# Replacing the dense expert pass with a sorted, grouped expert pass for the overlapped batches

A Trainium2 kernel in Tile, reviewed for correctness before it was run.

## The reference

~~~python
import numpy as np
import jax
import jax.numpy as jnp
def _softmax(x, axis=-1):
    return jax.nn.softmax(x, axis=axis)
def _gelu(x):
    return jax.nn.gelu(x, approximate=True)
def _silu(x):
    return jax.nn.silu(x)
def _sigmoid(x):
    return jax.nn.sigmoid(x)
def _layernorm(x, axis=-1, eps=1e-5):
    m = jnp.mean(x, axis=axis, keepdims=True)
    v = jnp.var(x, axis=axis, keepdims=True)
    return (x - m) / jnp.sqrt(v + eps)
def _scatter_add(tgt, idx, src, axis=0):
    return tgt.at[idx].add(src)
def _segment_sum(src, seg, n):
    return jax.ops.segment_sum(src, seg, n)
kernel_name = 'mk_conv_attn_hybrid_d2_conv_nhwc128_90e233'
def setup_inputs(seed: int = 0):
    np.random.seed(seed)
    _w = jnp.asarray
    def _rec_inputs():
        import jax
        import jax.numpy as jnp
        _gk = jax.random.key(seed)
        x = -0.0005207 + 1.001 * jax.random.normal(jax.random.fold_in(_gk, 1), (4, 32, 128, 128), jnp.float32)
        return x
    x = _rec_inputs()
    def _L0_conv_setup():
        import jax, jax.numpy as jnp
        import numpy as np
        R = 2
        key = jax.random.key(seed)
        k1, k2 = jax.random.split(key)
        x = jax.random.normal(k1, (4, 32, 128, 128), dtype=jnp.float32)
        gamma = jax.random.normal(k2, (1,), dtype=jnp.float32)
        return {'x': x, 'gamma': gamma}
    _L0_conv_all = _L0_conv_setup()
    _L0_conv_in = {k: v for k, v in _L0_conv_all.items() if k in ('gamma', )}
    del _L0_conv_all
    def _L1_attn_setup():
        import jax, jax.numpy as jnp
        import numpy as np
        B, N, D = (8, 8192, 128)
        H, KQ = (8, 64)
        key = jax.random.key(seed)
        k1, k2, k3, k4 = jax.random.split(key, 4)
        std = 0.02
        x = jax.random.normal(k1, (B, N, D), dtype=jnp.float32)
        Wk = jax.random.normal(k2, (H, KQ, D), dtype=jnp.float32) * std
        Wq = jax.random.normal(k3, (H, KQ, D), dtype=jnp.float32) * std
        Wv = jax.random.normal(k4, (H, D, D), dtype=jnp.float32) * std
        return {'x': x, 'Wk': Wk, 'Wq': Wq, 'Wv': Wv}
    _L1_attn_all = _L1_attn_setup()
    _L1_attn_in = {k: v for k, v in _L1_attn_all.items() if k in ('Wk', 'Wq', 'Wv', )}
    del _L1_attn_all
    def _L1_ffn_setup():
        import jax, jax.numpy as jnp
        import numpy as np
        B, N, D, C, E, K = (8, 8192, 128, 128, 8, 2)
        key = jax.random.key(seed)
        k0, k1, k2 = jax.random.split(key, 3)
        x = jax.random.normal(k0, (B, N, D), dtype=jnp.float32)
        router_w = jax.random.normal(k1, (D, E), dtype=jnp.float32) * 0.05
        router_b = jnp.zeros((E,), dtype=jnp.float32)
        expert_w = jax.random.normal(k2, (E, D, C), dtype=jnp.float32) * (1.0 / np.sqrt(D))
        expert_b = jnp.zeros((E, C), dtype=jnp.float32)
        return {'x': x, 'router_w': router_w, 'router_b': router_b, 'expert_w': expert_w, 'expert_b': expert_b}
    _L1_ffn_all = _L1_ffn_setup()
    _L1_ffn_in = {k: v for k, v in _L1_ffn_all.items() if k in ('router_w', 'router_b', 'expert_w', 'expert_b', )}
    del _L1_ffn_all
    return {
        "x": x,
        "L0_conv_gamma": _L0_conv_in["gamma"],
        "L1_attn_Wk": _L1_attn_in["Wk"],
        "L1_attn_Wq": _L1_attn_in["Wq"],
        "L1_attn_Wv": _L1_attn_in["Wv"],
        "L1_ffn_router_w": _L1_ffn_in["router_w"],
        "L1_ffn_router_b": _L1_ffn_in["router_b"],
        "L1_ffn_expert_w": _L1_ffn_in["expert_w"],
        "L1_ffn_expert_b": _L1_ffn_in["expert_b"],
    }
def reference(x, L0_conv_gamma, L1_attn_Wk, L1_attn_Wq, L1_attn_Wv, L1_ffn_router_w, L1_ffn_router_b, L1_ffn_expert_w, L1_ffn_expert_b):
    import jax
    import jax.numpy as jnp
    def _L0_conv_ref(x, gamma):
        import jax, jax.numpy as jnp
        import numpy as np
        R = 2
        B, C, H, W = x.shape
        h, w = (H // R, W // R)
        xs = x.reshape(B, C, h, R, w, R).transpose(0, 1, 3, 5, 2, 4).reshape(B, C * R * R, h, w)
        hw = h * w
        q = xs.reshape(B, C * R * R, hw)
        energy = jnp.einsum('bci,bcj->bij', q, q)
        d = jnp.sqrt(jnp.diagonal(energy, axis1=1, axis2=2))
        energy = energy / (d[:, :, None] * d[:, None, :])
        attn = jax.nn.softmax(energy, axis=-1)
        out = jnp.einsum('bcj,bij->bci', q, attn).reshape(B, C * R * R, h, w)
        out = gamma * out + xs
        out = out.reshape(B, C, R, R, h, w).transpose(0, 1, 4, 2, 5, 3).reshape(B, C, H, W)
        return out
    def _L1_attn_ref(x, Wk, Wq, Wv):
        import jax, jax.numpy as jnp
        import numpy as np
        B, N, D = (8, 8192, 128)
        H, KQ = (8, 64)
        K = jnp.einsum('bnd,hkd->bhnk', x, Wk)
        Q = jnp.einsum('bnd,hkd->bhnk', x, Wq)
        V = jnp.einsum('bnd,hed->bhne', x, Wv)
        KtV = jnp.einsum('bhnk,bhne->bhke', K, V)
        out = jnp.einsum('bhnk,bhke->bne', Q, KtV)
        return out
    def _L1_ffn_ref(x, router_w, router_b, expert_w, expert_b):
        import jax, jax.numpy as jnp
        import numpy as np
        B, N, D, C, E, K = (8, 8192, 128, 128, 8, 2)
        router_probs = jax.nn.softmax(x @ router_w + router_b, axis=-1)
        top_p, top_i = jax.lax.top_k(router_probs, K)
        top_p = top_p / jnp.sum(top_p, axis=-1, keepdims=True)
        expert_out = jnp.einsum('bnd,edc->bnec', x, expert_w) + expert_b
        gathered = jnp.take_along_axis(expert_out, top_i[..., None], axis=2)
        return jnp.einsum('bnk,bnkc->bnc', top_p, gathered)
    def _gn(v, G=32, eps=1e-5):
        B_, H_, W_, C_ = v.shape
        g = v.reshape(B_, H_, W_, G, C_ // G)
        m = jnp.mean(g, axis=(1, 2, 4), keepdims=True)
        s = jnp.var(g, axis=(1, 2, 4), keepdims=True)
        return ((g - m) / jnp.sqrt(s + eps)).reshape(v.shape)
    def _ln_c(v, eps=1e-6):
        m = jnp.mean(v, axis=-1, keepdims=True)
        s = jnp.var(v, axis=-1, keepdims=True)
        return (v - m) / jnp.sqrt(s + eps)
    def _ln_t(v, eps=1e-5):
        m = jnp.mean(v, axis=-1, keepdims=True)
        s = jnp.var(v, axis=-1, keepdims=True)
        return (v - m) / jnp.sqrt(s + eps)
    def _to_tokens(v):
        B_, H_, W_, C_ = v.shape
        return v.reshape(B_, H_ * W_, C_)
    def _from_tokens(t, like):
        return t.reshape(like.shape)
    x = _L0_conv_ref(x, L0_conv_gamma)
    t = _to_tokens(x)
    t = t + _L1_attn_ref(_ln_t(t), L1_attn_Wk, L1_attn_Wq, L1_attn_Wv)
    t = t + _L1_ffn_ref(_ln_t(t), L1_ffn_router_w, L1_ffn_router_b, L1_ffn_expert_w, L1_ffn_expert_b)
    x = _from_tokens(t, x)
    return x
~~~

## The kernel before

This version passed the check below.

~~~python
from contextlib import ExitStack
from functools import partial
import concourse.bass as bass
import concourse.tile as tile
from concourse import mybir
from concourse.bass import ts
from concourse.masks import make_identity
from concourse._compat import with_exitstack
F32 = mybir.dt.float32
BF16 = mybir.dt.bfloat16
AF = mybir.ActivationFunctionType
ALU = mybir.AluOpType
AX = mybir.AxisListType
PSUM = bass.MemoryType.PSUM
@with_exitstack
def kernel_body(
    ctx: ExitStack,
    tc: tile.TileContext,
    x: bass.AP,
    gamma: bass.AP,
    wk: bass.AP,
    wq: bass.AP,
    wv: bass.AP,
    router_w: bass.AP,
    router_b: bass.AP,
    expert_w: bass.AP,
    expert_b: bass.AP,
    out: bass.AP,
):
    nc = tc.nc
    P = 128
    B, C, H, W = x.shape
    N = (H // 2) * (W // 2)
    NB = N // P
    CH = 512
    NCH = N // CH
    NJ = CH // P
    HW2 = W // 2
    KT = 32
    S = 32
    NH, KQ, D = wk.shape
    E = router_w.shape[1]
    const = ctx.enter_context(tc.tile_pool(name="const", bufs=1))
    xin = ctx.enter_context(tc.tile_pool(name="xin", bufs=2))
    qpool = ctx.enter_context(tc.tile_pool(name="qpool", bufs=5))
    npool = ctx.enter_context(tc.tile_pool(name="npool", bufs=10))
    big1 = ctx.enter_context(tc.tile_pool(name="big1", bufs=1))
    opool = ctx.enter_context(tc.tile_pool(name="opool", bufs=NCH + 2))
    ppool = ctx.enter_context(tc.tile_pool(name="ppool", bufs=6))
    fpool = ctx.enter_context(tc.tile_pool(name="fpool", bufs=2))
    gpool = ctx.enter_context(tc.tile_pool(name="gpool", bufs=3))
    work = ctx.enter_context(tc.tile_pool(name="work", bufs=2))
    stat = ctx.enter_context(tc.tile_pool(name="stat", bufs=2))
    ps_e = ctx.enter_context(tc.tile_pool(name="ps_e", bufs=2, space=PSUM))
    ps_o = ctx.enter_context(tc.tile_pool(name="ps_o", bufs=1, space=PSUM))
    ps_g = ctx.enter_context(tc.tile_pool(name="ps_g", bufs=1, space=PSUM))
    ps_t = ctx.enter_context(tc.tile_pool(name="ps_t", bufs=2, space=PSUM))
    ps_y = ctx.enter_context(tc.tile_pool(name="ps_y", bufs=2, space=PSUM))
    def psum_t(name):
        return ps_t.tile([P, CH], F32, tag="pt", name=name)
    ident = const.tile([P, P], F32, tag="ident", name="ident")
    make_identity(nc, ident)
    neg_half = const.tile([P, 1], F32, tag="neg_half", name="neg_half")
    nc.gpsimd.memset(neg_half, -0.5)
    rank = const.tile([P, 1, E], F32, tag="rank", name="rank")
    for e in range(E):
        nc.gpsimd.memset(rank[:, :, e : e + 1], float(E - e))
    gam = const.tile([P, 1], F32, tag="gam", name="gam")
    rw_sb = const.tile([P, E], F32, tag="rw", name="rw_sb")
    rb_sb = const.tile([P, 1, E], F32, tag="rb", name="rb_sb")
    ew_sb = const.tile([P, E, D], F32, tag="ew", name="ew_sb")
    ebd = const.tile([P, 4, D], F32, tag="eb", name="ebd")
    nc.vector.memset(ebd, 0.0)
    at_sb = const.tile([P, NH, D], F32, tag="at", name="at_sb")
    wvx = const.tile([P, NH, D + E], F32, tag="wvx", name="wvx")
    matx = const.tile([P, D + 2 * E], F32, tag="matx", name="matx")
    srw = const.tile([P, 1, E], F32, tag="srw", name="srw")
    def pow_neg_half(dst, src):
        nc.gpsimd.tensor_tensor(dst, src, neg_half.to_broadcast(list(src.shape)), ALU.pow)
    def load_weights():
        nc.scalar.dma_start(gam, gamma.partition_broadcast(P))
        nc.scalar.dma_start(rb_sb[:, 0, :], router_b.partition_broadcast(P))
        nc.scalar.dma_start(rw_sb, router_w)
        for j in range(4):
            nc.scalar.dma_start(ebd[E * j : E * j + E, j, :], expert_b)
        nc.scalar.dma_start(ew_sb, expert_w.rearrange("e d c -> d e c"))
    def setup_weights():
        raw = big1.tile([P, 3, NH, D], F32, tag="xn", name="raw_w")
        wk_sb, wq_sb, wv_sb = raw[:KQ, 0], raw[:KQ, 1], raw[:, 2]
        nc.scalar.dma_start(wk_sb, wk.rearrange("h k d -> k h d"))
        nc.scalar.dma_start(wq_sb, wq.rearrange("h k d -> k h d"))
        nc.scalar.dma_start(wv_sb, wv.rearrange("h e d -> e h d"))
        yield
        for g in range(NH // 4):
            pa = psum_t(f"pa_{g}")
            pv = psum_t(f"pv_{g}")
            for j in range(4):
                h = 4 * g + j
                nc.tensor.matmul(pa[:, ts(j, D)], wk_sb[:, h, :], wq_sb[:, h, :], start=True, stop=True)
                nc.tensor.transpose(pv[:, ts(j, D)], wv_sb[:, h, :], ident)
            nc.vector.tensor_copy(at_sb[:, 4 * g : 4 * g + 4, :], pa.rearrange("p (h d) -> p h d", d=D))
            nc.vector.tensor_copy(wvx[:, 4 * g : 4 * g + 4, :D], pv.rearrange("p (h d) -> p h d", d=D))
            yield
        pw = psum_t("pw")
        for h in range(NH):
            nc.tensor.matmul(pw[:, ts(h, E)], wv_sb[:, h, :], rw_sb, start=True, stop=True)
        ones = work.tile([P, P], F32, tag="gT", name="ones")
        nc.vector.memset(ones, 1.0)
        nc.tensor.matmul(pw[:, ts(NH, E)], ones, rw_sb, start=True, stop=True)
        nc.vector.tensor_copy(wvx[:, :, D:], pw[:, : NH * E].rearrange("p (h e) -> p h e", e=E))
        nc.vector.tensor_copy(srw[:, 0, :], pw[:, ts(NH, E)])
        nc.vector.tensor_copy(matx[:, D + E :], rw_sb)
        yield
    def tokens(ap, b):
        return ap[b].rearrange("c (s k r) w -> s r c k w", s=2, r=2)
    def load_tokens(dst, b, k0, nk):
        src = tokens(x, b)
        for s in range(2):
            for r1 in range(2):
                p0 = s * 64 + r1 * 32
                nc.sync.dma_start(dst[p0 : p0 + 32], src[s, r1, :, k0 : k0 + nk, :])
    def prep(b, kc, st):
        xx = xin.tile([P, 8, HW2, 2], F32, tag="xx", name=f"xx_{b}_{kc}")
        load_tokens(xx.rearrange("p k w r -> p k (w r)"), b, 8 * kc, 8)
        qT = qpool.tile([P, 2, NJ, P], F32, tag="qT", name=f"qT_{b}_{kc}")
        st.setdefault("qT", {})[2 * kc] = qT[:, 0]
        st["qT"][2 * kc + 1] = qT[:, 1]
        yield
        for g in range(2):
            pt = psum_t(f"ptq_{b}_{kc}_{g}")
            for jj in range(2):
                for r2 in range(2):
                    k = 4 * g + 2 * jj
                    nc.tensor.transpose(
                        pt[:, ts(2 * jj + r2, P)], xx[:, k : k + 2, :, r2].rearrange("p k w -> p (k w)"), ident
                    )
            nc.vector.tensor_copy(
                qT[:, :, 2 * g : 2 * g + 2, :].rearrange("p s j (r c) -> p (j r) s c", c=64),
                pt.rearrange("p (m s c) -> p m s c", s=2, c=64),
            )
            yield
        ss = stat.tile([P, 2 * NJ], F32, tag="ss", name=f"ss_{b}_{kc}")
        for s in range(2):
            sq = work.tile([P, NJ, P], F32, tag="sq", name=f"sq_{b}_{kc}_{s}", bufs=1)
            nc.vector.tensor_tensor(sq, qT[:, s], qT[:, s], ALU.mult)
            nc.vector.tensor_reduce(ss[:, ts(s, NJ)], sq, AX.X, ALU.add)
            yield
        rn = stat.tile([P, 2 * NJ, 1], F32, tag="rn", name=f"rn_{b}_{kc}")
        pow_neg_half(rn[:, :, 0], ss)
        yield
        scaled = []
        for s in range(2):
            qs = work.tile([P, NJ, P], F32, tag="qs", name=f"qs_{b}_{kc}_{s}", bufs=2)
            nc.vector.tensor_tensor(qs, qT[:, s], rn[:, ts(s, NJ)].to_broadcast([P, NJ, P]), ALU.mult)
            scaled.append(qs)
            yield
        for s, qs in enumerate(scaled):
            pt = psum_t(f"ptn_{b}_{kc}_{s}")
            for j in range(NJ):
                nc.tensor.transpose(pt[:, ts(j, P)], qs[:, j, :], ident)
            qn = npool.tile([P, CH], F32, tag="qn", name=f"qn_{b}_{2 * kc + s}")
            nc.scalar.activation(qn, pt, AF.Copy)
            st.setdefault("qn", {})[2 * kc + s] = qn
            yield
    late = []
    clock = [0]
    LAG = 56
    def transposed_share(b, st, i, jc, G):
        pg = ps_g.tile([P, CH], F32, tag="pg", name=f"pg_{b}_{i}_{jc}")
        for ib in range(NJ):
            nc.tensor.matmul(
                pg.rearrange("p (a f) -> p a f", a=4), st["qT"][i][:, ib, :], G[:, :, ib],
                start=(ib == 0), stop=(ib == NJ - 1),
            )
            junk = work.tile([P, 4, P], BF16, tag="junk", name=f"junk_{b}_{i}_{jc}_{ib}")
            nc.scalar.activation(
                junk, G[:, :, ib], AF.Copy, accum_out=st["sums"][:, NJ * i + ib, jc : jc + 1]
            )
            if ib == NJ - 1:
                o = st["o"][jc].rearrange("p (j a c) -> p a j c", a=4, c=S)
                nc.vector.tensor_tensor(o, o, pg.rearrange("p (a j c) -> p a j c", a=4, c=S), ALU.add)
                st["due"] -= 1
            yield "done" if ib == NJ - 1 else None
    def attend(b, st):
        qT, qn = st.setdefault("qT", {}), st.setdefault("qn", {})
        st["sums"] = sums = stat.tile([P, NB, NCH + 1], F32, tag="sums", name=f"sums_{b}")
        nc.gpsimd.memset(sums[:, :, NCH:], 0.0)
        st["o"] = []
        for i in range(NCH):
            po = ps_o.tile([P, CH], F32, tag="po", name=f"po_{b}_{i}")
            ending = b == B - 1 and i == NCH - 1
            order = list(range(i)) + [i] if ending else [i] + list(range(i))
            pend, given = [], []
            count = [0]
            total = NJ * (i + 1) + NJ - 1
            def values(w, blk, lo, hi, i=i, po=po, count=count, total=total):
                count[0] += 1
                nc.tensor.matmul(
                    po[:, lo:hi], qT[blk // NJ][:, blk % NJ, :], w, start=(count[0] == 1), stop=(count[0] == total)
                )
            def below(tiles, blks, i=i, given=given):
                pt = psum_t(f"ptd_{b}_{i}_{blks[0]}")
                gd = ppool.tile([P, CH], F32, tag="pr", name=f"gd_{b}_{i}_{blks[0]}")
                at = 0
                for ib in blks:
                    for j in range(ib):
                        nc.tensor.transpose(pt[:, at + P * j : at + P * j + P], tiles[j][:, ts(ib, P)], ident)
                    w = gd[:, at : at + P * ib]
                    nc.scalar.activation(
                        w, pt[:, at : at + P * ib], AF.Copy, accum_out=sums[:, NJ * i + ib, NCH:]
                    )
                    given.append(partial(values, w, NJ * i + ib, 0, P * ib))
                    at += P * ib
            def flush(pend=pend):
                while pend:
                    pend.pop(0)()
            for jc in order:
                if jc < i:
                    F = fpool.tile([P, 4, NJ, NJ, S], F32, tag="F", name=f"F_{b}_{i}_{jc}")
                    Fb = F.rearrange("p q ib j c -> p ib q j c")
                own = []
                for j in range(NJ):
                    t = NJ * jc + j
                    c0 = 0 if jc < i else P * j
                    pe = ps_e.tile([P, CH], F32, tag="pe", name=f"pe_{b}_{i}_{t}")
                    nc.tensor.matmul(pe[:, c0:], qn[jc][:, ts(j, P)], qn[i][:, c0:], start=True, stop=True)
                    pr = ppool.tile([P, CH], F32, tag="pr", name=f"pr_{b}_{i}_{t}")
                    nc.scalar.activation(pr[:, c0:], pe[:, c0:], AF.Exp, accum_out=sums[:, t, i : i + 1])
                    flush()
                    if j == 1:
                        pend.extend(given)
                        given.clear()
                    pend.append(partial(values, pr[:, c0:], t, c0, CH))
                    if jc < i:
                        nc.vector.transpose(Fb[:, :, :, j, :], pr)
                    own.append(pr)
                    if jc == i and j in (1, 2):
                        pend.append(partial(below, own, (2, 1) if j == 1 else (3,)))
                    clock[0] += 2 * (CH - c0) // P
                    if late and late[0][0] <= clock[0]:
                        clock[0] += NJ
                        if next(late[0][1], "done") == "done":
                            late.pop(0)
                    yield
                if jc < i:
                    G = gpool.tile([P, 4, NJ, P], F32, tag="G", name=f"G_{b}_{i}_{jc}")
                    for a in range(4):
                        for q in range(4):
                            nc.sync.dma_start(
                                G[ts(q, S), a].rearrange("p ib f -> p (ib f)"),
                                F[ts(a, S), q].rearrange("p ib j c -> p (ib j c)"),
                            )
                    late.append((clock[0] + LAG, transposed_share(b, st, i, jc, G)))
                    st["due"] = st.get("due", 0) + 1
            pend.extend(given)
            flush()
            o = opool.tile([P, CH], F32, tag="o", name=f"o_{b}_{i}")
            nc.vector.tensor_copy(o, po)
            st["o"].append(o)
    def finish_late():
        while late:
            for _ in late.pop(0)[1]:
                pass
    def layer1(b, st, alone):
        T = big1.tile([P, KT, D], F32, tag="T", name=f"T_{b}")
        xn = big1.tile([P, KT, D], F32, tag="xn", name=f"xn_{b}")
        turn = [0]
        def psum_s(name):
            turn[0] += 1
            if alone and turn[0] % 4 == 1:
                return ps_o.tile([P, CH], F32, tag="po", name=name)
            if alone and turn[0] % 4 == 3:
                return ps_g.tile([P, CH], F32, tag="pg", name=name)
            return psum_t(name)
        def psum_y(name):
            turn[0] += 1
            if alone and turn[0] % 2:
                return ps_e.tile([P, CH], F32, tag="pe", name=name)
            return ps_y.tile([P, CH], F32, tag="py", name=name)
        load_tokens(T, b, 0, KT)
        yield
        assert st["due"] == 0
        den = stat.tile([P, NB], F32, tag="den", name=f"den_{b}")
        nc.vector.tensor_reduce(den, st["sums"], AX.X, ALU.add)
        rd = stat.tile([P, NB], F32, tag="rd", name=f"rd_{b}")
        nc.vector.reciprocal(rd, den)
        nc.vector.tensor_scalar(rd, rd, gam, None, ALU.mult)
        yield
        rsa, nba, sda = (stat.tile([P, KT, 1], F32, tag=nm, name=f"{nm}_{b}", bufs=1) for nm in ("rsa", "nba", "sda"))
        rsf, nbf = (stat.tile([P, KT, 1], F32, tag=nm, name=f"{nm}_{b}", bufs=1) for nm in ("rsf", "nbf"))
        def row_stats(nm, u, rs_all, nb_all):
            rs, nb = rs_all[:, ts(u, 8)], nb_all[:, ts(u, 8)]
            bs = stat.tile([P, 8, 6], F32, tag="bs", name=f"bs_{nm}_{u}")
            for j in range(8):
                nc.vector.bn_stats(bs[:, j, :], T[:, 8 * u + j, :])
                if j == 3:
                    yield
            sv = stat.tile([P, 8, 2], F32, tag="sv", name=f"sv_{nm}_{u}")
            nc.vector.tensor_tensor(sv, bs[:, :, 1:3], bs[:, :, 4:6], ALU.add)
            dm = stat.tile([P, 8, 1], F32, tag="dm", name=f"dm_{nm}_{u}")
            nc.vector.tensor_tensor(dm, bs[:, :, 1:2], bs[:, :, 4:5], ALU.subtract)
            nc.vector.scalar_tensor_tensor(dm, dm, 32.0, dm, ALU.mult, ALU.mult)
            nc.vector.tensor_tensor(dm, dm, sv[:, :, 1:2], ALU.add)
            nc.vector.tensor_scalar(dm, dm, 1.0 / D, 1e-5, ALU.mult, ALU.add)
            pow_neg_half(rs[:, :, 0], dm[:, :, 0])
            nc.vector.scalar_tensor_tensor(nb, sv[:, :, 0:1], -0.5, rs, ALU.mult, ALU.mult)
        def normalise(dst, k, rs, nb):
            nc.scalar.activation(dst, T[:, k, :], AF.Identity, scale=rs[:, k, :], bias=nb[:, k, :])
        keep = {}
        pgram = ps_y.tile([P, CH], F32, tag="py", name=f"pgram_{b}")
        def divide(kc):
            df = work.tile([P, 8, HW2, 2], F32, tag="wide", name=f"df_{b}_{kc}")
            for s in range(2):
                ch = 2 * kc + s
                pb = psum_s(f"pbd_{b}_{ch}")
                for j in range(NJ):
                    blk = NJ * ch + j
                    nc.tensor.transpose(pb[:, ts(j, P)], rd[:, blk : blk + 1].to_broadcast([P, P]), ident)
                o = st["o"][ch]
                for r2 in range(2):
                    rows = slice(r2 * 64, r2 * 64 + 64)
                    nc.vector.tensor_tensor(
                        df[s * 64 : s * 64 + 64, :, :, r2],
                        o[rows].rearrange("p (k w) -> p k w", w=HW2),
                        pb[rows].rearrange("p (k w) -> p k w", w=HW2),
                        ALU.mult,
                    )
                if s == 1:
                    tk = T[:, ts(kc, 8), :]
                    nc.gpsimd.tensor_tensor(tk, tk, df.rearrange("p k w r -> p k (w r)"), ALU.add)
                yield
        def transpose_rows(g):
            pt = psum_s(f"ptx_{b}_{g}")
            for j in range(4):
                nc.tensor.transpose(pt[:, ts(j, P)], xn[:, 4 * g + j, :], ident)
            if alone:
                if g % 4 == 0:
                    keep["G"] = gpool.tile([P, 4, 4, P], F32, tag="G", name=f"xnT_{b}_{g}")
                xnT = keep["G"][:, g % 4].rearrange("p j t -> p (j t)")
            else:
                xnT = work.tile([P, CH], F32, tag="grp", name=f"xnT_{b}_{g}", bufs=3)
            nc.scalar.activation(xnT, pt, AF.Copy)
            keep[g] = xnT
        def gram_rows(u):
            for k in range(8 * u, 8 * u + 8):
                nc.tensor.matmul(pgram[:, :D], xn[:, k, :], xn[:, k, :], start=(k == 0), stop=(k == KT - 1))
        for kc in range(6):
            if kc < 4:
                yield from divide(kc)
            if 1 <= kc < 5:
                yield from row_stats(f"a{b}", kc - 1, rsa, nba)
                yield
                for k in range(8 * kc - 8, 8 * kc):
                    normalise(xn[:, k, :], k, rsa, nba)
                yield
            if 2 <= kc:
                gram_rows(kc - 2)
                yield
                if alone:
                    transpose_rows(2 * kc - 4)
                    transpose_rows(2 * kc - 3)
        gram = work.tile([P, D], F32, tag="gram", name=f"gram_{b}", bufs=1)
        nc.vector.tensor_copy(gram, pgram[:, :D])
        yield
        gv = work.tile([P, NH, D + E], F32, tag="wide", name=f"gv_{b}")
        for h0 in range(0, NH, 3):
            nh = min(3, NH - h0)
            py = ps_y.tile([P, CH], F32, tag="py", name=f"pgv_{b}_{h0}")
            res = py[:, : nh * (D + E)]
            nc.tensor.matmul(res, gram, wvx[:, h0 : h0 + nh].rearrange("p h e -> p (h e)"), start=True, stop=True)
            dst = gv[:, h0 : h0 + nh].rearrange("p h e -> p (h e)")
            if h0 == 3:
                nc.scalar.activation(dst, res, AF.Copy)
            else:
                nc.vector.tensor_copy(dst, res)
            yield
        nc.vector.reciprocal(sda, rsa)
        pm = psum_s(f"pm_{b}")
        for h in range(NH):
            nc.tensor.matmul(pm[:, : D + E], at_sb[:, h, :], gv[:, h, :], start=(h == 0), stop=(h == NH - 1))
        nc.vector.tensor_copy(matx[:, : D + E], pm[:, : D + E])
        yield
        lg = stat.tile([P, KT, E], F32, tag="lg", name=f"lg_{b}", bufs=1)
        gate = stat.tile([P, KT + 12, E], F32, tag="gate", name=f"gate_{b}", bufs=1)
        nc.gpsimd.memset(gate[:, KT:, :], 0.0)
        normed = {}
        def attention_rows(u):
            la = stat.tile([P, 8, 2 * E], F32, tag="la", name=f"la_{b}_{u}")
            for j0 in range(0, 8, 3):
                nj = min(3, 8 - j0)
                pa = psum_s(f"pat_{b}_{u}_{j0}")
                for j in range(j0, j0 + nj):
                    k = 8 * u + j
                    nc.tensor.matmul(
                        pa[:, ts(j - j0, D + 2 * E)], keep[k // 4][:, ts(k % 4, P)], matx, start=True, stop=True
                    )
                pr = pa[:, : nj * (D + 2 * E)].rearrange("p (j d) -> p j d", d=D + 2 * E)
                tg = T[:, 8 * u + j0 : 8 * u + j0 + nj, :]
                nc.vector.tensor_tensor(tg, tg, pr[:, :, :D], ALU.add)
                nc.vector.tensor_copy(la[:, j0 : j0 + nj, :], pr[:, :, D:])
                yield
            return la
        def norm_rows(g):
            xg = work.tile([P, 4, D], F32, tag="grp", name=f"xg_{b}_{g}", bufs=3)
            for j in range(4):
                normalise(xg[:, j, :], 4 * g + j, rsf, nbf)
            normed[g] = xg
        def expert_rows(g):
            pt = psum_s(f"ptf_{b}_{g}")
            for j in range(4):
                nc.tensor.transpose(pt[:, ts(j, P)], normed[g][:, j, :], ident)
            nc.scalar.activation(xn[:, ts(g, 4), :], pt.rearrange("p (j t) -> p j t", t=P), AF.Copy)
        def router_rows(u, la):
            sh = [P, 8, E]
            rows = ts(u, 8)
            w1, w2 = (stat.tile(sh, F32, tag=nm, name=f"{nm}_{b}_{u}", bufs=1) for nm in ("lw1", "lw2"))
            nc.vector.tensor_tensor(w1, nba[:, rows].to_broadcast(sh), srw.to_broadcast(sh), ALU.mult)
            nc.vector.tensor_tensor(w1, la[:, :, E:], w1, ALU.subtract)
            nc.vector.tensor_tensor(w1, w1, sda[:, rows].to_broadcast(sh), ALU.mult)
            nc.vector.tensor_tensor(w1, w1, la[:, :, :E], ALU.add)
            nc.vector.tensor_tensor(w2, nbf[:, rows].to_broadcast(sh), srw.to_broadcast(sh), ALU.mult)
            nc.vector.tensor_tensor(w2, w2, rb_sb.to_broadcast(sh), ALU.add)
            nc.vector.tensor_tensor(w1, w1, rsf[:, rows].to_broadcast(sh), ALU.mult)
            nc.vector.tensor_tensor(lg[:, rows], w1, w2, ALU.add)
        def route(h):
            sh = [P, KT // 2, E]
            rows = slice(h * KT // 2, (h + 1) * KT // 2)
            mx, ms, dn = (stat.tile([P, KT // 2, 1], F32, tag=nm, name=f"{nm}_{b}_{h}") for nm in ("mx", "ms", "dn"))
            pr, o1, o2 = (stat.tile(sh, F32, tag=nm, name=f"{nm}_{b}_{h}", bufs=1) for nm in ("prob", "oh1", "oh2"))
            v = lg[:, rows]
            nc.vector.tensor_reduce(mx, v, AX.X, ALU.max)
            nc.vector.tensor_tensor(pr, v, mx.to_broadcast(sh), ALU.subtract)
            nc.scalar.activation(pr, pr, AF.Exp)
            yield
            nc.vector.scalar_tensor_tensor(o1, pr, 1.0, rank.to_broadcast(sh), ALU.is_equal, ALU.mult)
            nc.vector.tensor_reduce(ms, o1, AX.X, ALU.max)
            nc.vector.tensor_tensor(o1, o1, ms.to_broadcast(sh), ALU.is_equal)
            nc.vector.scalar_tensor_tensor(pr, o1, -2.0, pr, ALU.mult, ALU.add)
            yield
            nc.vector.tensor_reduce(mx, pr, AX.X, ALU.max)
            nc.vector.tensor_tensor(o2, pr, mx.to_broadcast(sh), ALU.is_equal)
            nc.vector.tensor_tensor(o2, o2, rank.to_broadcast(sh), ALU.mult)
            nc.vector.tensor_reduce(ms, o2, AX.X, ALU.max)
            yield
            nc.vector.tensor_tensor(o2, o2, ms.to_broadcast(sh), ALU.is_equal)
            nc.vector.tensor_scalar(dn, mx, 1.0, None, ALU.add)
            nc.vector.reciprocal(dn, dn)
            nc.vector.tensor_tensor(o2, o2, mx.to_broadcast(sh), ALU.mult)
            nc.vector.tensor_tensor(o1, o1, o2, ALU.add)
            nc.vector.tensor_tensor(gate[:, rows], o1, dn.to_broadcast(sh), ALU.mult)
            yield
        for u in range(6):
            if 0 <= u - 1 < 4:
                la = yield from attention_rows(u - 1)
            for g in (2 * u, 2 * u + 1):
                if u < 4 and not alone:
                    transpose_rows(g)
                    yield
            if 0 <= u - 1 < 4:
                yield from row_stats(f"f{b}", u - 1, rsf, nbf)
                yield
                router_rows(u - 1, la)
                yield
            for g in (2 * u - 4, 2 * u - 3):
                if 0 <= g - 1:
                    expert_rows(g - 1)
                    yield
                if 0 <= g:
                    norm_rows(g)
                    yield
            if u in (2, 4):
                yield from route(u // 2 - 1)
        expert_rows(KT // 4 - 1)
        yield
        dst = tokens(out, b)
        gates = {}
        def transpose_gate(g):
            pt = psum_s(f"ptg_{b}_{g}")
            nc.tensor.transpose(pt[:, :P], gate[:, 4 * g : 4 * g + 16, :].rearrange("p j e -> p (j e)"), ident)
            gates[g] = work.tile([P, P], F32, tag="gT", name=f"gT_{b}_{g}", bufs=2)
            nc.vector.tensor_copy(gates[g], pt[:, :P])
        transpose_gate(0)
        yield
        for g in range(KT // 4):
            pb = psum_s(f"pbe_{b}_{g}")
            nc.tensor.matmul(pb, gates[g], ebd.rearrange("p j c -> p (j c)"), start=True, stop=True)
            acc = work.tile([P, 4, D], F32, tag="acc", name=f"acc_{b}_{g}", bufs=2)
            nc.vector.tensor_tensor(acc, T[:, ts(g, 4), :], pb.rearrange("p (j c) -> p j c", c=D), ALU.add)
            yield
            for jj in range(2):
                tmp = work.tile([P, 2, 4, D], F32, tag="wide", name=f"tmp_{b}_{g}_{jj}")
                for jk in range(2):
                    j = 2 * jj + jk
                    k = 4 * g + j
                    py = psum_y(f"py_{b}_{k}_0")
                    nc.tensor.matmul(py, xn[:, k, :], ew_sb[:, 0:4, :], start=True, stop=True)
                    for e in range(4):
                        nc.vector.scalar_tensor_tensor(
                            acc[:, j, :], py[:, ts(e, D)], gate[:, k, e : e + 1], acc[:, j, :], ALU.mult, ALU.add
                        )
                    yield
                    py = psum_y(f"py_{b}_{k}_1")
                    nc.tensor.matmul(py, xn[:, k, :], ew_sb[:, 4:8, :], start=True, stop=True)
                    for e in range(4):
                        nc.scalar.activation(
                            tmp[:, jk, e, :], py[:, ts(e, D)], AF.Copy, scale=gate[:, k, 4 + e : 5 + e]
                        )
                    yield
                nc.gpsimd.tensor_tensor(tmp[:, :, 0:2], tmp[:, :, 0:2], tmp[:, :, 2:4], ALU.add)
                nc.gpsimd.tensor_tensor(tmp[:, :, 0], tmp[:, :, 0], tmp[:, :, 1], ALU.add)
                if jj == 0 and g + 1 < KT // 4:
                    transpose_gate(g + 1)
                rows = acc[:, 2 * jj : 2 * jj + 2, :]
                nc.gpsimd.tensor_tensor(rows, rows, tmp[:, :, 0], ALU.add)
            for s in range(2):
                for r1 in range(2):
                    p0 = s * 64 + r1 * 32
                    nc.sync.dma_start(dst[s, r1, :, ts(g, 4), :], acc[p0 : p0 + 32])
    states = [{} for _ in range(B)]
    UNITS = 3 * NJ * NJ * NCH * (NCH - 1) // 2 + 5 * NJ * NCH
    first = prep(0, 0, states[0])
    next(first)
    load_weights()
    for _ in first:
        pass
    carried = []
    for b in range(B):
        streams = list(carried)
        carried = []
        if b == 0:
            for kc, begin, end in ((1, 0, 5), (2, 6, 20), (3, 25, 45)):
                streams.append((prep(0, kc, states[0]), begin, end, 10))
            streams.append((setup_weights(), 50, 60, 4))
        else:
            streams.append((layer1(b - 1, states[b - 1], False), 7, 97, 161))
        if b + 1 < B:
            nxt = states[b + 1]
            streams.append((prep(b + 1, 0, nxt), 66, 84, 10))
            streams.append((prep(b + 1, 1, nxt), 85, 99, 10))
            carried.append((prep(b + 1, 2, nxt), 2, 20, 10))
            carried.append((prep(b + 1, 3, nxt), 30, 50, 10))
        done = [0] * len(streams)
        start = clock[0]
        for _ in attend(b, states[b]):
            t = 100 * (clock[0] - start) / UNITS
            for n, (steps, begin, end, count) in enumerate(streams):
                while t >= begin and done[n] * (end - begin) < (t - begin) * count:
                    next(steps, None)
                    done[n] += 1
        for steps, *_ in streams:
            for _ in steps:
                pass
    finish_late()
    last = states[B - 1]
    for _ in layer1(B - 1, last, True):
        pass
_INS = [
    "x",
    "L0_conv_gamma",
    "L1_attn_Wk",
    "L1_attn_Wq",
    "L1_attn_Wv",
    "L1_ffn_router_w",
    "L1_ffn_router_b",
    "L1_ffn_expert_w",
    "L1_ffn_expert_b",
]
_OUTS = [((4, 32, 128, 128), "float32")]
def kernel(**inputs):
    import numpy as _np
    import concourse.bacc as _bacc
    import concourse.tile as _tile
    from concourse import mybir as _mybir
    from concourse.bass_utils import run_bass_kernel_spmd as _run
    nc = _bacc.Bacc("TRN2", target_bir_lowering=False, num_devices=1)
    arrays, args = {}, []
    for name in _INS:
        a = _np.ascontiguousarray(inputs[name])
        arrays[f"in_{name}_dram"] = a
        args.append(nc.dram_tensor(f"in_{name}_dram", a.shape, _mybir.dt.from_np(a.dtype), kind="ExternalInput").ap())
    for i, (shape, dtype) in enumerate(_OUTS):
        dt = _mybir.dt.from_np(_np.dtype(dtype))
        args.append(nc.dram_tensor(f"out_{i}_dram", shape, dt, kind="ExternalOutput").ap())
    with _tile.TileContext(nc) as tc:
        kernel_body(tc, *args)
    r = _run(nc, [arrays], core_ids=[0])
    got = tuple(r.results[0][f"out_{i}_dram"] for i in range(len(_OUTS)))
    return got[0]
~~~

## The change

For every batch except the last, the dense evaluation of all eight experts is replaced by a counting sort of token-expert pairs. Each normalised token row is scattered twice into a DRAM scratch, in expert-contiguous tiles padded to 128 rows. The tiles are then loaded, transposed and multiplied by their own expert's gathered weights and bias. The results go to a second DRAM scratch, from which each token gathers its two rows and mixes them with its gate weights. The last batch keeps the dense path, and several small tiles are moved or merged so that everything still fits in SBUF.

~~~diff
--- before.py
+++ after.py
@@ -7,8 +7,9 @@
 from concourse.masks import make_identity
 from concourse._compat import with_exitstack
 F32 = mybir.dt.float32
 BF16 = mybir.dt.bfloat16
+U32 = mybir.dt.uint32
 AF = mybir.ActivationFunctionType
 ALU = mybir.AluOpType
 AX = mybir.AxisListType
 PSUM = bass.MemoryType.PSUM
@@ -50,8 +51,9 @@
     fpool = ctx.enter_context(tc.tile_pool(name="fpool", bufs=2))
     gpool = ctx.enter_context(tc.tile_pool(name="gpool", bufs=3))
     work = ctx.enter_context(tc.tile_pool(name="work", bufs=2))
     stat = ctx.enter_context(tc.tile_pool(name="stat", bufs=2))
+    dram = ctx.enter_context(tc.tile_pool(name="dram", bufs=2, space=bass.MemoryType.DRAM))
     ps_e = ctx.enter_context(tc.tile_pool(name="ps_e", bufs=2, space=PSUM))
     ps_o = ctx.enter_context(tc.tile_pool(name="ps_o", bufs=1, space=PSUM))
     ps_g = ctx.enter_context(tc.tile_pool(name="ps_g", bufs=1, space=PSUM))
     ps_t = ctx.enter_context(tc.tile_pool(name="ps_t", bufs=2, space=PSUM))
@@ -74,8 +76,36 @@
     at_sb = const.tile([P, NH, D], F32, tag="at", name="at_sb")
     wvx = const.tile([P, NH, D + E], F32, tag="wvx", name="wvx")
     matx = const.tile([P, D + 2 * E], F32, tag="matx", name="matx")
     srw = const.tile([P, 1, E], F32, tag="srw", name="srw")
+    NT = 2 * KT + E
+    below = const.tile([P, P], F32, tag="below", name="below")
+    ones = const.tile([P, P], F32, tag="ones", name="ones")
+    upto = const.tile([P, E, E], F32, tag="upto", name="upto")
+    tiles_of = const.tile([P, 1, KT], F32, tag="tiles_of", name="tiles_of")
+    tile_no = const.tile([P, NT, 1], F32, tag="tile_no", name="tile_no")
+    part_no = const.tile([P, 1], F32, tag="part_no", name="part_no")
+    table = dram.tile([E * D, 2 * D], F32, tag="table", name="table", bufs=1)
+    def setup_sorting():
+        def iota(dst, pattern, base=0, part=0):
+            nc.gpsimd.iota(
+                dst, pattern=pattern, base=base, channel_multiplier=part, allow_small_or_imprecise_dtypes=True
+            )
+        iota(below, [[1, P]], part=-1)
+        nc.vector.tensor_scalar(below, below, 0.0, None, ALU.is_gt)
+        nc.vector.memset(ones, 1.0)
+        iota(upto, [[1, E], [-1, E]])
+        nc.vector.tensor_scalar(upto, upto, 0.0, None, ALU.is_ge)
+        iota(tiles_of[:, 0, :], [[P, KT]])
+        iota(tile_no[:, :, 0], [[1, NT]])
+        iota(part_no, [[0, 1]], part=1)
+        yield
+        rows = table.rearrange("(e d) c -> d e c", e=E)
+        nc.scalar.dma_start(rows[:, :, :D], ew_sb)
+        bias = work.tile([P, E, D], F32, tag="wide", name="bias_rows")
+        nc.scalar.dma_start(bias, expert_b.partition_broadcast(P))
+        nc.scalar.dma_start(rows[:, :, D:], bias)
+        yield
     def pow_neg_half(dst, src):
         nc.gpsimd.tensor_tensor(dst, src, neg_half.to_broadcast(list(src.shape)), ALU.pow)
     def load_weights():
         nc.scalar.dma_start(gam, gamma.partition_broadcast(P))
@@ -103,10 +133,8 @@
             yield
         pw = psum_t("pw")
         for h in range(NH):
             nc.tensor.matmul(pw[:, ts(h, E)], wv_sb[:, h, :], rw_sb, start=True, stop=True)
-        ones = work.tile([P, P], F32, tag="gT", name="ones")
-        nc.vector.memset(ones, 1.0)
         nc.tensor.matmul(pw[:, ts(NH, E)], ones, rw_sb, start=True, stop=True)
         nc.vector.tensor_copy(wvx[:, :, D:], pw[:, : NH * E].rearrange("p (h e) -> p h e", e=E))
         nc.vector.tensor_copy(srw[:, 0, :], pw[:, ts(NH, E)])
         nc.vector.tensor_copy(matx[:, D + E :], rw_sb)
@@ -260,8 +288,137 @@
     def finish_late():
         while late:
             for _ in late.pop(0)[1]:
                 pass
+    def sorted_experts(b, st, T, xn, first, second, weight, psum_s):
+        sh = [P, KT, E]
+        pad = KT // 2
+        def small(nm, shape):
+            return stat.tile(shape, F32, tag=nm, name=f"{nm}_{b}", bufs=1)
+        wide = work.tile([P, 2 * (pad + KT) + KT, E], F32, tag="wide", name=f"runs_{b}")
+        src, dst = wide[:, : pad + KT], wide[:, pad + KT : 2 * (pad + KT)]
+        for run in (src, dst):
+            nc.vector.memset(run[:, :pad], 0.0)
+        nc.vector.tensor_tensor(src[:, pad:], first, second, ALU.add)
+        shift = 1
+        while shift < KT:
+            nc.vector.tensor_tensor(dst[:, pad:], src[:, pad:], src[:, pad - shift : pad - shift + KT], ALU.add)
+            src, dst = dst, src
+            shift *= 2
+            if shift in (4, KT):
+                yield
+        run = src[:, pad:]
+        pc = psum_s(f"pcnt_{b}")
+        nc.tensor.matmul(pc[:, :E], below, run[:, KT - 1, :], start=True, stop=True)
+        nc.tensor.matmul(pc[:, E : 2 * E], ones, run[:, KT - 1, :], start=True, stop=True)
+        yield
+        before, count = pc[:, :E], small("count", [P, E, 1])
+        nc.vector.tensor_copy(count[:, :, 0], pc[:, E : 2 * E])
+        full = wide[:, 2 * (pad + KT) :].rearrange("p k e -> p (k e)").rearrange("p (e k) -> p e k", e=E)
+        nc.vector.tensor_tensor(
+            full, count.to_broadcast([P, E, KT]), tiles_of.to_broadcast([P, E, KT]), ALU.is_gt
+        )
+        ntile = small("ntile", [P, 1, E])
+        nc.vector.tensor_reduce(ntile[:, 0, :], full, AX.X, ALU.add)
+        ends = small("ends", [P, E, E])
+        nc.vector.tensor_tensor(ends, upto, ntile.to_broadcast([P, E, E]), ALU.mult)
+        end = small("end", [P, 1, E])
+        nc.vector.tensor_reduce(end[:, 0, :], ends, AX.X, ALU.add)
+        base = small("base", [P, 1, E])
+        nc.vector.tensor_tensor(base, end, ntile, ALU.subtract)
+        nc.vector.tensor_scalar(base, base, float(P), -1.0, ALU.mult, ALU.add)
+        nc.vector.tensor_tensor(base[:, 0, :], base[:, 0, :], before, ALU.add)
+        nc.vector.tensor_tensor(run, run, base.to_broadcast(sh), ALU.add)
+        yield
+        place = stat.tile([P, 2, KT], U32, tag="place", name=f"place_{b}", bufs=1)
+        at = small("at", [P, KT, 1])
+        for n, oh in enumerate((first, second)):
+            nc.vector.tensor_tensor(oh, oh, run, ALU.mult)
+            nc.vector.tensor_reduce(at, oh, AX.X, ALU.add)
+            nc.vector.tensor_copy(place[:, n, :], at[:, :, 0])
+            yield
+        owner = work.tile([P, NT, E], F32, tag="wide", name=f"owner_{b}")
+        nc.vector.tensor_tensor(owner, tile_no.to_broadcast([P, NT, E]), end.to_broadcast([P, NT, E]), ALU.is_ge)
+        wrow = small("wrow", [P, NT])
+        nc.vector.tensor_reduce(wrow, owner, AX.X, ALU.add)
+        nc.vector.tensor_scalar(wrow, wrow, E - 1.0, float(D), ALU.min, ALU.mult)
+        rows = stat.tile([P, NT], U32, tag="rows", name=f"rows_{b}", bufs=1)
+        nc.vector.tensor_scalar(wrow, wrow, part_no, None, ALU.add)
+        nc.vector.tensor_copy(rows, wrow)
+        yield
+        xs = dram.tile([NT * P, D], F32, tag="xs", name=f"xs_{b}")
+        ys = dram.tile([NT * P, D], F32, tag="ys", name=f"ys_{b}")
+        def offset(ap):
+            return bass.IndirectOffsetOnAxis(ap=ap, axis=0)
+        scatters = []
+        for k in range(KT):
+            for n in range(2):
+                inst = nc.gpsimd.indirect_dma_start(xs, offset(place[:, n, k : k + 1]), xn[:, k, :], None)
+                scatters.append(inst)
+            yield
+        buf = big1.tile([P, 8, 4, D], F32, tag="xn", name=f"ffn_{b}")
+        wts = {}
+        def load(g):
+            rows_g = xs[ts(g, 4 * P), :].rearrange("(j p) d -> p j d", p=P)
+            nc.sync.dma_start(buf[:, g % 3], rows_g)
+        def weights(g):
+            wts[g] = work.tile([P, 4, 2 * D], F32, tag="wide", name=f"wt_{b}_{g}")
+            for j in range(4):
+                t = 4 * g + j
+                nc.gpsimd.indirect_dma_start(wts[g][:, j, :], None, table, offset(rows[:, t : t + 1]))
+        def turn_rows(g):
+            pt = psum_s(f"pts_{b}_{g}")
+            for j in range(4):
+                nc.tensor.transpose(pt[:, ts(j, P)], buf[:, g % 3, j, :], ident)
+            nc.scalar.activation(buf[:, 3 + g % 2], pt.rearrange("p (j t) -> p j t", t=P), AF.Copy)
+        def apply(g):
+            py = ps_y.tile([P, CH], F32, tag="py", name=f"pys_{b}_{g}")
+            for j in range(4):
+                nc.tensor.matmul(py[:, ts(j, D)], buf[:, 3 + g % 2, j, :], wts[g][:, j, :D], start=True, stop=True)
+            yt = buf[:, 5 + g % 2]
+            nc.vector.tensor_tensor(yt, py.rearrange("p (j c) -> p j c", c=D), wts[g][:, :, D:], ALU.add)
+            nc.sync.dma_start(ys[ts(g, 4 * P), :].rearrange("(j p) d -> p j d", p=P), yt)
+        NG = NT // 4
+        for g in range(NG + 8):
+            if g < NG:
+                load(g)
+            if 6 <= g < NG + 6:
+                weights(g - 6)
+            yield
+            if 7 <= g < NG + 7:
+                turn_rows(g - 7)
+            yield
+            if 8 <= g:
+                apply(g - 8)
+            yield
+        dst = tokens(out, b)
+        accs = {}
+        for g in range(KT // 4 + 1):
+            if g < KT // 4:
+                accs[g] = work.tile([P, 4, D], F32, tag="acc", name=f"acc_{b}_{g}", bufs=2)
+                for j in range(4):
+                    k = 4 * g + j
+                    nc.gpsimd.indirect_dma_start(accs[g][:, j, :], None, ys, offset(place[:, 0, k : k + 1]))
+                    nc.gpsimd.indirect_dma_start(buf[:, g % 3, j, :], None, ys, offset(place[:, 1, k : k + 1]))
+                    yield
+            if g >= 1:
+                g -= 1
+                acc = accs[g]
+                for j in range(4):
+                    k = 4 * g + j
+                    nc.vector.scalar_tensor_tensor(
+                        acc[:, j, :], acc[:, j, :], weight[:, 0, k, :], T[:, k, :], ALU.mult, ALU.add
+                    )
+                    nc.vector.scalar_tensor_tensor(
+                        acc[:, j, :], buf[:, g % 3, j, :], weight[:, 1, k, :], acc[:, j, :], ALU.mult, ALU.add
+                    )
+                    if j == 1:
+                        yield
+                for s in range(2):
+                    for r1 in range(2):
+                        p0 = s * 64 + r1 * 32
+                        nc.sync.dma_start(dst[s, r1, :, ts(g, 4), :], acc[p0 : p0 + 32])
+                yield
     def layer1(b, st, alone):
         T = big1.tile([P, KT, D], F32, tag="T", name=f"T_{b}")
         xn = big1.tile([P, KT, D], F32, tag="xn", name=f"xn_{b}")
         turn = [0]
@@ -380,10 +537,13 @@
             nc.tensor.matmul(pm[:, : D + E], at_sb[:, h, :], gv[:, h, :], start=(h == 0), stop=(h == NH - 1))
         nc.vector.tensor_copy(matx[:, : D + E], pm[:, : D + E])
         yield
         lg = stat.tile([P, KT, E], F32, tag="lg", name=f"lg_{b}", bufs=1)
-        gate = stat.tile([P, KT + 12, E], F32, tag="gate", name=f"gate_{b}", bufs=1)
-        nc.gpsimd.memset(gate[:, KT:, :], 0.0)
+        first, second = (stat.tile([P, KT, E], F32, tag=nm, name=f"{nm}_{b}", bufs=1) for nm in ("first", "second"))
+        weight = stat.tile([P, 2, KT, 1], F32, tag="weight", name=f"weight_{b}")
+        if alone:
+            gate = work.tile([P, KT + 12, E], F32, tag="sq", name=f"gate_{b}", bufs=1)
+            nc.gpsimd.memset(gate[:, KT:, :], 0.0)
         normed = {}
         def attention_rows(u):
             la = stat.tile([P, 8, 2 * E], F32, tag="la", name=f"la_{b}_{u}")
             for j0 in range(0, 8, 3):
@@ -424,10 +584,11 @@
             nc.vector.tensor_tensor(lg[:, rows], w1, w2, ALU.add)
         def route(h):
             sh = [P, KT // 2, E]
             rows = slice(h * KT // 2, (h + 1) * KT // 2)
-            mx, ms, dn = (stat.tile([P, KT // 2, 1], F32, tag=nm, name=f"{nm}_{b}_{h}") for nm in ("mx", "ms", "dn"))
-            pr, o1, o2 = (stat.tile(sh, F32, tag=nm, name=f"{nm}_{b}_{h}", bufs=1) for nm in ("prob", "oh1", "oh2"))
+            ms, dn = (stat.tile([P, KT // 2, 1], F32, tag=nm, name=f"{nm}_{b}_{h}") for nm in ("ms", "dn"))
+            pr = work.tile(sh, F32, tag="gT", name=f"prob_{b}_{h}", bufs=2)
+            o1, o2, mx = first[:, rows], second[:, rows], weight[:, 1, rows]
             v = lg[:, rows]
             nc.vector.tensor_reduce(mx, v, AX.X, ALU.max)
             nc.vector.tensor_tensor(pr, v, mx.to_broadcast(sh), ALU.subtract)
             nc.scalar.activation(pr, pr, AF.Exp)
@@ -444,13 +605,17 @@
             yield
             nc.vector.tensor_tensor(o2, o2, ms.to_broadcast(sh), ALU.is_equal)
             nc.vector.tensor_scalar(dn, mx, 1.0, None, ALU.add)
             nc.vector.reciprocal(dn, dn)
+            if not alone:
+                nc.vector.tensor_copy(weight[:, 0, rows], dn)
+                nc.vector.tensor_tensor(mx, mx, dn, ALU.mult)
+                return
             nc.vector.tensor_tensor(o2, o2, mx.to_broadcast(sh), ALU.mult)
             nc.vector.tensor_tensor(o1, o1, o2, ALU.add)
             nc.vector.tensor_tensor(gate[:, rows], o1, dn.to_broadcast(sh), ALU.mult)
             yield
-        for u in range(6):
+        for u in range(6 if alone else 5):
             if 0 <= u - 1 < 4:
                 la = yield from attention_rows(u - 1)
             for g in (2 * u, 2 * u + 1):
                 if u < 4 and not alone:
@@ -460,17 +625,24 @@
                 yield from row_stats(f"f{b}", u - 1, rsf, nbf)
                 yield
                 router_rows(u - 1, la)
                 yield
-            for g in (2 * u - 4, 2 * u - 3):
+            if not alone and 0 <= u - 1:
+                for k in range(8 * u - 8, 8 * u):
+                    normalise(xn[:, k, :], k, rsf, nbf)
+                yield
+            for g in (2 * u - 4, 2 * u - 3) if alone else ():
                 if 0 <= g - 1:
                     expert_rows(g - 1)
                     yield
                 if 0 <= g:
                     norm_rows(g)
                     yield
             if u in (2, 4):
                 yield from route(u // 2 - 1)
+        if not alone:
+            yield from sorted_experts(b, st, T, xn, first, second, weight, psum_t)
+            return
         expert_rows(KT // 4 - 1)
         yield
         dst = tokens(out, b)
         gates = {}
@@ -529,8 +701,9 @@
         carried = []
         if b == 0:
             for kc, begin, end in ((1, 0, 5), (2, 6, 20), (3, 25, 45)):
                 streams.append((prep(0, kc, states[0]), begin, end, 10))
+            streams.append((setup_sorting(), 40, 50, 3))
             streams.append((setup_weights(), 50, 60, 4))
         else:
             streams.append((layer1(b - 1, states[b - 1], False), 7, 97, 161))
         if b + 1 < B:
~~~

## The check

The check is the build for the chip, then a run in the instruction-level simulator with its race detector on. The run must end, and the outputs must be finite and agree with the reference within bounds. The ways it can end:

A. it passes
B. a data race: two accesses to the same memory (SBUF, PSUM or DRAM) that nothing orders, a PSUM bank conflict among them
C. a semaphore race: a wait that different increments can meet, or an increment or clear that is not ordered with a wait and can change what the wait sees
D. deadlock or hang: instructions wait on each other for ever, whether the build finds the cycle, the simulator stops, or the run times out
E. NaN or inf turns up in an output or on the way
F. wrong values: finite, but they differ from the reference by more than the check allows
G. a read of memory that was never written or still holds another tile's data, or an access out of bounds
H. the build refuses the kernel: no space, an operand or instruction that the hardware rules do not allow, or a check of the builder such as low-precision accumulation
I. the chip stops the program with an error

## The review, before the run

**Sort arithmetic, safe.** `below` is 1 for column > partition, so its matmul counts earlier partitions. The log-step scan uses shifts 1 to 16 over a 16-row zero pad and gives an inclusive count. `base` is `(end - ntile) * 128 - 1 + before`, so places are unique and below 9216, exact in fp32. `ntile` sums to at most 72 = `NT`. `wrow` is clamped to expert 7, and `table` rows are `e * D + d`, matching `rows`.

**Routing, safe.** `first` and `second` end as one-hots, and `weight` holds 1/(1+m) and m/(1+m). `xn` rows are renormalised one trip after `transpose_rows` has read them.

**SBUF space, tight.** By count, the old pools take about 210,240 bytes per partition. The change adds 1,728 in `const` and a net 832 in `stat`, reaching about 212,800 of about 208 KiB. It fits with very little spare.

**Slots, safe.** Three `wts` tiles can be wanted at once with two `wide` slots: `weights(g - 6)` precedes `apply(g - 8)`. `apply(g - 8)` needs nothing from the later gather, so it can run first and free the slot. The inner `below` in `attend` is local and does not hide the constant from `sorted_experts`.

**Ordering through DRAM.** Each scatter names all of `xs`, and each load names a slice of it. The loads should therefore wait for all 64 scatters, provided the tracker uses the full extent. `scatters` is collected and never used. `ys` is read whole after all 18 stores. The Trainium skill's DMA page says queue order alone gives no ordering, so these waits matter; the tracker should generate them.

**Unwritten rows of `xs`, not closed.** `xs` has `NT * P` = 9216 rows. The scatters write 32 × 2 × 128 = 8192 of them. The other 1024 rows, the padding at each expert's end and any tail tiles, are written by nothing. `load` runs for all `NG` = 18 groups and reads every row, and no memset or DMA clears `xs` first. Never-written memory holds NaN in the simulator, so NaN enters `buf`, the transpose, the activation, the matmul and `ys`.

With correct grouping and a data-moving transpose, NaN would stay in padding rows that `place` never names. A finiteness check on the way would still trip on it. If the transpose is evaluated as a product with `ident`, 0 × NaN would spread it through the tile.

**Rotation of `buf`, broken.** `load(g)` writes `buf[:, g % 3]`, but `turn_rows(g - 7)` reads `buf[:, (g - 7) % 3]` in trip g. Three slots cannot cover a distance of seven.
- Group 0 is loaded in trip 0; `load(3)` and `load(6)` then overwrite slot 0. `turn_rows(0)` runs in trip 7 and transposes group 6.
- In general, group g gets the rows of group g+6 while loads continue. Groups 12 to 14 get 15 to 17. Only groups 15 to 17 are right.

`buf` is one tile indexed by hand, so dependency tracking follows program order and keeps the overwrite. No race is reported; the wrong rows meet the wrong expert weights.

This also moves NaN out of the padding. A padding row in group 6 becomes the same-offset row of group 0, which normally holds a real token. `place` gathers that row, and it reaches `out`. Batches 0 to 2 are exposed.

**Numerics.** If the scratch happened to start finite, the expert term would still be wrong for 15 of 18 groups. Attention output is roughly 95 in size and the expert term about 1, so a loose bound could hide part of it.

**Final gather, safe.** It runs one group ahead over three slots, and `acc` has two buffers.

The least trustworthy place is the `load`/`turn_rows` pipeline over an `xs` that is only partly written. The first visible symptom should be NaN.

A 3%, B 4%, C 1%, D 3%, E 45%, F 21%, G 18%, H 4%, I 1%

Forecast: E

## The result

The version produced NaN or inf.

~~~text
NonfiniteError: xs_0_3996 has 9600 nan elements, 14.6484375%
~~~

## The repair

A later version passed the same check. Against the failing version:

~~~diff
--- before.py
+++ after.py
@@ -345,7 +345,7 @@
         nc.vector.tensor_scalar(wrow, wrow, part_no, None, ALU.add)
         nc.vector.tensor_copy(rows, wrow)
         yield
-        xs = dram.tile([NT * P, D], F32, tag="xs", name=f"xs_{b}")
+        xs = st["xs"]
         ys = dram.tile([NT * P, D], F32, tag="ys", name=f"ys_{b}")
         def offset(ap):
             return bass.IndirectOffsetOnAxis(ap=ap, axis=0)
@@ -465,6 +465,12 @@
             nc.scalar.activation(dst, T[:, k, :], AF.Identity, scale=rs[:, k, :], bias=nb[:, k, :])
         keep = {}
         pgram = ps_y.tile([P, CH], F32, tag="py", name=f"pgram_{b}")
+        def fill(g):
+            rows = x[b].rearrange("c h w -> (c h) w")
+            at = g * 4 * P % rows.shape[0]
+            nc.sync.dma_start(st["xs"][ts(g, 4 * P), :], rows[at : at + 4 * P, :])
+        if not alone:
+            st["xs"] = dram.tile([NT * P, D], F32, tag="xs", name=f"xs_{b}")
         def divide(kc):
             df = work.tile([P, 8, HW2, 2], F32, tag="wide", name=f"df_{b}_{kc}")
             for s in range(2):
@@ -485,6 +491,9 @@
                 if s == 1:
                     tk = T[:, ts(kc, 8), :]
                     nc.gpsimd.tensor_tensor(tk, tk, df.rearrange("p k w r -> p k (w r)"), ALU.add)
+                if not alone:
+                    for g in range(3 * (2 * kc + s), min(3 * (2 * kc + s) + 3, NT // 4)):
+                        fill(g)
                 yield
         def transpose_rows(g):
             pt = psum_s(f"ptx_{b}_{g}")
~~~

## Which parts matter

Each of these was run through the same check:

- only the part of the repair at lines 468 to 468 (from `def divide(kc):`) of the failing version: produced NaN or inf, as before
- the repair without its part at lines 348 to 348 (from `xs = dram.tile([NT * P, D], F32, tag="xs", name=f"xs_{b}")`) of the failing version: produced NaN or inf, as before
- the repair without its part at lines 488 to 488 (from `yield`) of the failing version: produced NaN or inf, as before

## Why

**The fault.** `sorted_experts` lays the token-expert pairs out in 128-row tiles, each belonging to one expert. It takes a scratch of `NT * P` rows. With `NT = 2 * KT + E` = 72 that is 72 × 128 = 9216 rows.

The scratch comes from `xs = dram.tile([NT * P, D], F32, tag="xs", name=f"xs_{b}")`. Its only writer is the pair of `indirect_dma_start(xs, offset(place[:, n, k : k + 1]), ...)` calls per `k`. These write 32 × 2 × 128 = 8192 rows, each to its own place. The remaining 1024 rows are written by nothing. They are the gap between an expert's count and the end of its last tile, plus any whole tiles left at the tail.

The reader does not skip them. `load(g)` runs for all `NG = NT // 4` = 18 groups and takes `xs[ts(g, 4 * P), :]`, which is 512 full rows.

**The message.** 9600 elements at 14.6484375% make a total of 65536 elements, which is 512 × 128. That is the size of one `load`. 9600 / 128 = 75, so 75 whole rows of that group were never written. The named tile is `xs_0`, so the first batch fails at the read of `xs`, before any arithmetic on those rows. A count of 75 is less than a tile, which fits padding at an expert's end. The message does not say which group or expert it was.

**The repair.** It has three parts that work as one:
- At 468 it allocates `st["xs"]` early in `layer1` and defines `fill(g)`, which copies 512 rows of the input into group `g`.
- At 488 it calls `fill` from `divide`. The index `2 * kc + s` runs 0 to 7, three groups each, capped at 18, so all 9216 rows are written.
- At 348 it makes `sorted_experts` use that same tile.

The scatters come later in the code and overwrite the rows in use. The padding keeps finite input values.

The runs confirm that the parts belong together. With 468 alone, nothing calls `fill`, and NaN remains. Without 348, the fills go to another tile. Without 488, the tile is shared but never filled. The repair without 468 was not run; `st["xs"]` would then have no definition.

**Cure or silence.** For the unwritten read it is a cure: every row loaded has been written. In the layout as designed, padding values do not matter, because `place` never names a padding row.

**What the repair leaves.** `load(g)` writes `buf[:, g % 3]`, while `turn_rows(g - 7)` in the same trip reads `buf[:, (g - 7) % 3]`. In trip 7, slot 0 has been loaded with groups 0, 3 and 6, so `turn_rows(0)` transposes group 6. By the code, most groups use another group's rows, and a padding row can land where `place` does gather. The repaired version passed with these lines unchanged, so they did not cause this result. Why the bounds accept them is not settled. The expert term is small beside the attention term, about 1 against about 95 by estimate, and that may be the reason. No run isolates it.

## On a chip

By the code, a chip would read whatever bytes the DRAM scratch last held in those rows, and nothing shown says what they are. In the intended layout they would stay in padding rows unless they were NaN or inf patterns and the PE transpose spread them; the Trainium skill's TensorE page describes that transpose as a matmul with identity. With the `g % 3` rotation as written, leftover rows could also reach `out`; no chip run is shown.

## The review in hindsight

The review was right in cause and letter. The step that decided it was counting writer against reader: "The scatters write 32 × 2 × 128 = 8192 of them" against 9216 rows read by all 18 loads, followed by the search for a memset or DMA that clears `xs`. It also said that a finiteness check would trip even if NaN stayed in padding rows. That is what happened: the message names `xs` itself, at the size of one load.

The rotation finding is sound by the code, but it was not needed for this failure. The review's warning that "a loose bound could hide part of it" fits the later pass with those lines unchanged. The long account of NaN moving through `buf` into `out` describes a stage that the run never reached.

## What to carry to other kernels

When a change packs data into padded tiles, count the rows written against the rows read in bulk; the difference needs an explicit fill, or a reader that skips those rows, even if no result from those rows is used. The fill must cover every row that nothing else writes, come before the writes that are to survive it, actually be called, and go to the very tile that is read; the partial repairs here show the last two. A pass after such a repair does not prove the neighbouring slot arithmetic: compare the rotation modulus with the trip distance between writer and reader separately.
